# A change to a kernel

A Trainium2 kernel in Tile. Each change is traced through the code before it is run; then its result is given, and at the end why.

## The inputs

From the reference program:

~~~python
kernel_name = 'mk_recurrent_d1_jaxref_r4_1ce301'
~~~

The reference program's inputs, by name, type and shape:

~~~text
L0_attn_x: float32 [2, 2048, 256]
L0_attn_W_qkv: float32 [768, 256]
L0_attn_W_proj: float32 [256, 256]
L0_attn_b_proj: float32 [256]
L0_attn_ln_gamma: float32 [256]
L0_attn_ln_beta: float32 [256]
L0_attn_spatial_centers: float32 [256, 2]
L0_ffn_wqkv: float32 [2, 256, 1536]
L0_ffn_q_scale: float32 [2, 64]
L0_ffn_k_scale: float32 [2, 64]
L0_ffn_wo: float32 [2, 512, 256]
L0_ffn_ln_g: float32 [2, 256]
L0_ffn_ln_b: float32 [2, 256]
L0_ffn_w1: float32 [2, 256, 1364]
L0_ffn_b1: float32 [2, 1364]
L0_ffn_w2: float32 [2, 682, 256]
L0_ffn_b2: float32 [2, 256]
~~~

## The kernel

This version passes the check below. Parts that the changes do not touch are left out, as marked.

~~~python
from contextlib import ExitStack
import numpy as np
import concourse.bass as bass
import concourse.tile as tile
from concourse import mybir
from concourse._compat import with_exitstack
from concourse.bass_isa import ReduceOp
from concourse.masks import make_identity
F32 = mybir.dt.float32
AF = mybir.ActivationFunctionType
ALU = mybir.AluOpType
AX = mybir.AxisListType
PSUM = bass.MemoryType.PSUM
B, N, D = 2, 2048, 256
P = 128
NT = N // P
CH = 512
NCH = N // CH
TPC = CH // P
EPS = 1e-5
NG, GH, HD, HP = 4, 4, 16, 32
NC_SP = 256
DEPTH, H2, HD2, INNER = 2, 8, 64, 512
HID = 682
NM = (HID + P - 1) // P
MASKED = -1e30
@with_exitstack
def gated_recurrent_kernel(ctx: ExitStack, tc: tile.TileContext, t: dict, out: bass.AP):
    nc = tc.nc
    xf = t["x"].rearrange("b n d -> (b n) d")
    x_ch = xf.rearrange("(c t p) d -> c p t d", t=TPC, p=P)
    out_ch = out.rearrange("b n d -> (b n) d").rearrange("(c t p) d -> c p t d", t=TPC, p=P)
    const = ctx.enter_context(tc.tile_pool(name="const", bufs=1))
    ident = const.tile([P, P], F32, name="ident")
    make_identity(nc, ident)
    eps_t = const.tile([P, 1], F32, name="eps_t")
    nc.gpsimd.memset(eps_t, EPS)
    mean_w = const.tile([P, P], F32, name="mean_w")
    nc.gpsimd.memset(mean_w, 1.0 / D)
    vecs = const.tile([P, DEPTH, 2 * NM + 6], F32, name="vecs")
    nc.scalar.dma_start(vecs, t["vecs"])
    b2_row = const.tile([P, D], F32, name="b2_row")
    nc.scalar.dma_start(b2_row, t["b2"][DEPTH - 1 : DEPTH, :].to_broadcast([P, D]))
    xA = [const.tile([P, 2, N + 1], F32, name=f"xA{b}") for b in range(B)]
    for b in range(B):
        nc.gpsimd.memset(xA[b][:, :, 0:1], 0.0)
    dram = ctx.enter_context(tc.tile_pool(name="dram", bufs=1, space=bass.MemoryType.DRAM))
    s_out = [dram.tile([P, TPC, D], F32, name=f"s_out{c}") for c in range(B * NCH)]
    with tc.tile_pool(name="s", bufs=1) as sp:
        s_all = sp.tile([P, B * NT, D], F32, name="s_all")
        norms(tc, t, xA, s_all, ident, eps_t, x_ch)
        global_attention(tc, t, xA, s_all, s_out, ident)
    ffn_branch(tc, t, xA, s_out, ident, eps_t, mean_w, vecs, b2_row, x_ch, out_ch)
def norms(tc, t, xA, s_all, ident, eps_t, x_ch):
    nc = tc.nc
    with tc.tile_pool(name="ln", bufs=2) as lp, tc.tile_pool(name="ln1", bufs=1) as lp1, tc.tile_pool(
        name="ln_ps", bufs=4, space=PSUM
    ) as lps:
        gam = lp1.tile([P, D], F32, name="gam")
        nc.scalar.dma_start(gam, t["ln_gamma"][None, :].to_broadcast([P, D]))
        bet = lp1.tile([P, D], F32, name="bet")
        nc.scalar.dma_start(bet, t["ln_beta"][None, :].to_broadcast([P, D]))
        bpr = lp1.tile([P, D], F32, name="bpr")
        nc.scalar.dma_start(bpr, t["b_proj"][None, :].to_broadcast([P, D]))
        nc.vector.tensor_add(bet, bet, bpr)
        def stats(src, c, tag):
            mv = lp.tile([P, TPC, 2], F32, tag=f"mv{tag}", name=f"mv{tag}_{c}")
            for i in range(TPC):
                st = lp.tile([P, 6], F32, tag=f"st{tag}", name=f"st{tag}_{c}_{i}", bufs=4)
                nc.vector.bn_stats(st, src[:, i, :])
                nc.vector.bn_aggr(mv[:, i, :], st)
            rs = lp.tile([P, TPC], F32, tag=f"rs{tag}", name=f"rs{tag}_{c}")
            nc.scalar.activation(rs, mv[:, :, 1], AF.Sqrt, bias=eps_t)
            nc.vector.reciprocal(rs, rs)
            return mv, rs
        for c in range(B * NCH):
            b, cc = divmod(c, NCH)
            xt = lp.tile([P, TPC, D], F32, tag="xt", name=f"xt_{c}", bufs=3)
            nc.sync.dma_start(xt, x_ch[c])
            mv, rs = stats(xt, c, "a")
            xn = lp.tile([P, TPC, D], F32, tag="xn", name=f"xn_{c}")
            for i in range(TPC):
                nc.vector.tensor_scalar(
                    xn[:, i, :], xt[:, i, :], mv[:, i, 0:1], rs[:, i : i + 1], ALU.subtract, ALU.mult
                )
            for k in range(2):
                pt = lps.tile([P, CH], F32, tag="pt", name=f"pt_{c}_{k}")
                for i in range(TPC):
                    nc.tensor.transpose(pt[:, i * P : (i + 1) * P], xn[:, i, k * P : (k + 1) * P], ident)
                nc.scalar.copy(xA[b][:, k, 1 + cc * CH : 1 + (cc + 1) * CH], pt)
            mv, rs = stats(xn, c, "b")
            sl = s_all[:, c * TPC : (c + 1) * TPC, :]
            for i in range(TPC):
                nc.vector.tensor_scalar(
                    sl[:, i, :], xn[:, i, :], mv[:, i, 0:1], rs[:, i : i + 1], ALU.subtract, ALU.mult
                )
            nc.gpsimd.tensor_mul(sl, sl, gam[:, None, :].to_broadcast([P, TPC, D]))
            nc.gpsimd.tensor_add(sl, sl, bet[:, None, :].to_broadcast([P, TPC, D]))
def spatial_bias(tc, t, pool):
    nc = tc.nc
    bias = pool.tile([P, 2, NC_SP], F32, name="bias")
    bias_last = pool.tile([1, NC_SP], F32, name="bias_last")
    with tc.tile_pool(name="sb", bufs=1) as sp:
        cb = sp.tile([P, NC_SP, 2], F32, name="cb")
        nc.sync.dma_start(
            cb.rearrange("p n c -> p (n c)"),
            t["centers"].rearrange("n c -> (n c)")[None, :].to_broadcast([P, 2 * NC_SP]),
        )
        cp = sp.tile([P, 3, 2], F32, name="cp")
        nc.gpsimd.memset(cp, 0.0)
        nc.sync.dma_start(cp[1:P, 0, :], t["centers"][0 : P - 1, :])
        nc.sync.dma_start(cp[:, 1, :], t["centers"][P - 1 : 2 * P - 1, :])
        nc.sync.dma_start(cp[0:1, 2, :], t["centers"][2 * P - 1 : 2 * P, :])
        dy = sp.tile([P, NC_SP], F32, name="dy")
        for kt in range(3):
            rows = P if kt < 2 else 1
            d = bias[:, kt, :] if kt < 2 else bias_last
            nc.vector.tensor_scalar(d, cb[:rows, :, 0], cp[:rows, kt, 0:1], None, ALU.subtract)
            nc.vector.tensor_mul(d, d, d)
            nc.vector.tensor_scalar(dy[:rows], cb[:rows, :, 1], cp[:rows, kt, 1:2], None, ALU.subtract)
            nc.vector.tensor_mul(dy[:rows], dy[:rows], dy[:rows])
            nc.vector.tensor_add(d, d, dy[:rows])
            nc.scalar.activation(d, d, AF.Sqrt)
        nc.vector.memset(bias[0:1, 0, :], 0.0)
        mx = sp.tile([P, 1], F32, name="mx")
        nc.vector.tensor_reduce(mx, bias.rearrange("p k n -> p (k n)"), AX.X, ALU.max)
        mx1 = sp.tile([1, 1], F32, name="mx1")
        nc.vector.tensor_reduce(mx1, bias_last, AX.X, ALU.max)
        nc.vector.tensor_max(mx[0:1], mx[0:1], mx1)
        mxa = sp.tile([P, 1], F32, name="mxa")
        nc.gpsimd.partition_all_reduce(mxa, mx, P, ReduceOp.max)
        on = sp.tile([P, 1], F32, name="on")
        nc.vector.tensor_scalar(on, mxa, 1e-6, -0.1, ALU.is_gt, ALU.mult)
        co = sp.tile([P, 1], F32, name="co")
        nc.vector.tensor_scalar_max(co, mxa, 1e-6)
        nc.vector.reciprocal(co, co)
        nc.vector.tensor_mul(co, co, on)
        nc.vector.tensor_scalar_mul(bias, bias, co)
        nc.vector.tensor_scalar_mul(bias_last, bias_last, co[0:1])
    return bias, bias_last
PATTERN = (
    "S0 S3 P1 P2 S0 P3 V V P2 P0 S3 S1 P1 P0 S3 S2 P1 S0 S2 P3 X P3 P0 S1 S2 X S1 P0 P2 S3 S1 S0 P2 P3 V V P1 S2"
).split()
SPAN = 4
LEAD = 4
LAG = 2
NB = 4
def global_attention(tc, t, xA, s_all, s_out, ident):
    nc = tc.nc
    with ExitStack() as ctx:
        cp = ctx.enter_context(tc.tile_pool(name="ga_c", bufs=1))
        bias, bias_last = spatial_bias(tc, t, cp)
        p2 = ctx.enter_context(tc.tile_pool(name="ga_2", bufs=2))
        psr = ctx.enter_context(tc.tile_pool(name="ps_r", bufs=1, space=PSUM))
        w = {}
        for n in ("wq", "wk", "wv"):
            w[n] = cp.tile([P, 2, NG * P], F32, name=n)
            nc.scalar.dma_start(w[n], t[n])
        wp = cp.tile([P, NG, D], F32, name="wp")
        nc.scalar.dma_start(wp, t["wp"])
        ones = cp.tile([P, 2 * P + 1], F32, name="ones")
        nc.scalar.dma_start(ones, t["ones"])
        ones_row, ones_col = ones[:, P : 2 * P], ones[:, 2 * P :]
        negm = [cp.tile([P, TPC * GH, HP], F32, name=f"negm{i}") for i in range(2)]
        for m in negm:
            nc.gpsimd.memset(m, 0.0)
        ctx.enter_context(tc.manual_schedule())
        units = [(b, g, qc) for b in range(B) for g in range(NG) for qc in range(NCH)]
        groups = [(b, g) for b in range(B) for g in range(NG)]
        turn = {"s": 0, "p": 0}
        def bank(name, shape=(P, CH), ring="s"):
            turn[ring] += 1
            return psr.tile(list(shape), F32, tag=f"{ring}{turn[ring] % NB}", name=name)
        qkv = {}
        def open_group(gi):
            b, g = groups[gi]
            qkv[gi] = (
                p2.tile([P, N], F32, tag="qT", name=f"qT_{b}_{g}"),
                p2.tile([P, N], F32, tag="kT", name=f"kT_{b}_{g}"),
                p2.tile([P, NT, P], F32, tag="v", name=f"v_{b}_{g}"),
            )
        def prep_qk(gi, n, c):
            b, g = groups[gi]
            dst = qkv[gi][0 if n == "wq" else 1][:, c * CH : (c + 1) * CH]
            ps = bank(f"pp_{b}_{g}_{c}_{n}")
            for k in range(2):
                nc.tensor.matmul(
                    ps, w[n][:, k, g * P : (g + 1) * P], xA[b][:, k, 1 + c * CH : 1 + (c + 1) * CH],
                    start=(k == 0), stop=(k == 1),
                )
            if n == "wq":
                nc.scalar.activation(dst, ps, AF.Copy, scale=HD ** -0.5)
            else:
                nc.scalar.activation(dst, ps, AF.Identity, bias=ones_col)
        def prep_v(gi, c):
            b, g = groups[gi]
            ps = bank(f"pv_{b}_{g}_{c}", (P, TPC, P))
            for i in range(TPC):
                at = 1 + c * CH + i * P
                for k in range(2):
                    nc.tensor.matmul(
                        ps[:, i, :], xA[b][:, k, at : at + P], w["wv"][:, k, g * P : (g + 1) * P],
                        start=(k == 0), stop=(k == 1),
                    )
            nc.vector.tensor_add(
                qkv[gi][2][:, c * TPC : (c + 1) * TPC, :], ps, ones_row[:, None, :].to_broadcast([P, TPC, P])
            )
        def prep_pieces(gi):
            return (
                [lambda: open_group(gi)]
                + [(lambda c=c: prep_qk(gi, "wk", c)) for c in range(NCH)]
                + [(lambda c=c: prep_qk(gi, "wq", c)) for c in range(NCH)]
                + [(lambda c=c: prep_v(gi, c)) for c in range(NCH)]
            )
        mxs, qas = {}, {}
        taken = [0] * GH
        def max_piece(j):
            n, at = divmod(taken[j], TPC * NCH)
            if n >= len(units):
                return
            taken[j] += 1
            i, c = divmod(at, NCH)
            b, g, qc = units[n]
            qT, kT, _ = qkv[b * NG + g]
            if n not in mxs:
                mxs[n] = p2.tile([P, TPC * GH, NCH], F32, tag="mx", name=f"mx_{n}")
            rows = slice(j * HP, (j + 1) * HP)
            ps = bank(f"pm_{n}_{i}_{c}_{j}", ring="p")
            q0 = qc * CH + i * P
            nc.tensor.matmul(
                ps, qT[rows, q0 : q0 + P], kT[rows, c * CH : (c + 1) * CH], start=True, stop=True
            )
            nc.vector.tensor_reduce(mxs[n][:, i * GH + j, c : c + 1], ps, AX.X, ALU.max)
            if all(x >= (n + 1) * TPC * NCH for x in taken):
                nc.vector.tensor_reduce(negm[n % 2][:, :, HD : HD + 1], mxs[n], AX.X, ALU.max, negate=True)
                others.insert(0, lambda: augment(n))
        def augment(n):
            b, g, qc = units[n]
            nm = negm[n % 2]
            ps = bank(f"pn_{n}")
            for i in range(TPC):
                nc.tensor.transpose(
                    ps[:, i * P : (i + 1) * P],
                    nm[:, i * GH : (i + 1) * GH, :].rearrange("p j d -> p (j d)"),
                    ident,
                )
            qas[n] = p2.tile([P, CH], F32, tag="qa", name=f"qa_{n}")
            nc.vector.tensor_add(qas[n], qkv[b * NG + g][0][:, qc * CH : (qc + 1) * CH], ps)
        es = {}
        scored = [0] * GH
        summed = [0]
        pos, os = {}, {}
        def score_piece(j):
            n, kt = divmod(scored[j], NT)
            if n >= len(units):
                return
            scored[j] += 1
            b, g, qc = units[n]
            kT = qkv[b * NG + g][1]
            rows = slice(j * HP, (j + 1) * HP)
            ps = bank(f"ps_{n}_{kt}_{j}")
            nc.tensor.matmul(ps, kT[rows, kt * P : (kt + 1) * P], qas[n][rows, :], start=True, stop=True)
            if qc == 0 and kt < 3:
                bt = bias[:, kt, :] if kt < 2 else bias_last
                m = bt.shape[0]
                nc.vector.tensor_add(ps[:m, 1 : 1 + NC_SP], ps[:m, 1 : 1 + NC_SP], bt)
            e = p2.tile([P, CH], F32, tag="e", name=f"e_{n}_{kt}_{j}", bufs=20)
            nc.scalar.activation(e, ps, AF.Exp)
            es[n, kt, j] = e
        def sum_piece():
            n, kt = divmod(summed[0] - LAG, NT)
            summed[0] += 1
            if n < 0 or n >= len(units):
                return
            b, g, qc = units[n]
            v = qkv[b * NG + g][2]
            if kt % 2 == 0:
                pos[n] = bank(f"po_{n}_{kt}", ring="p")
            for j in range(GH):
                nc.tensor.matmul(
                    pos[n][j * HP : (j + 1) * HP, :], v[:, kt, j * HP : (j + 1) * HP], es.pop((n, kt, j)),
                    start=(kt % 2 == 0), stop=(kt % 2 == 1),
                )
            if kt == 1:
                os[n] = p2.tile([P, CH], F32, tag="o", name=f"o_{n}")
                nc.scalar.copy(os[n], pos.pop(n))
            elif kt % 2 == 1:
                part = p2.tile([P, CH], F32, tag="part", name=f"part_{n}_{kt}", bufs=3)
                nc.scalar.copy(part, pos.pop(n))
                nc.gpsimd.tensor_add(os[n], os[n], part)
            if kt == NT - 1:
                after.append(lambda: others.insert(0, lambda: sums(n, os.pop(n))))
        def sums(n, o):
            ps = bank(f"pd_{n}", (P, TPC, P))
            for i in range(TPC):
                nc.tensor.transpose(ps[:, i, :], o[:, i * P : (i + 1) * P], ident)
            rd = p2.tile([P, TPC, GH, 1], F32, tag="rd", name=f"rd_{n}")
            nc.vector.reciprocal(
                rd, ps.rearrange("p i (j d) -> p i j d", d=HP)[:, :, :, HD : HD + 1]
            )
            rb = p2.tile([P, TPC, GH, HP], F32, tag="rb", name=f"rb_{n}", bufs=1)
            nc.gpsimd.tensor_copy(rb, rd.to_broadcast([P, TPC, GH, HP]))
            others.insert(0, lambda: normalize(n, o, rb))
        def normalize(n, o, rb):
            ps = bank(f"pr_{n}")
            for i in range(TPC):
                nc.tensor.transpose(
                    ps[:, i * P : (i + 1) * P], rb[:, i].rearrange("p j d -> p (j d)"), ident
                )
            nc.vector.tensor_mul(o, o, ps)
            others[:0] = [lambda: project(n, o, 0), lambda: project(n, o, 2)]
        def project(n, o, i):
            b, g, qc = units[n]
            ps = bank(f"px_{n}_{i}", (P, 2, D))
            for ii in range(2):
                nc.tensor.matmul(
                    ps[:, ii, :], o[:, (i + ii) * P : (i + ii + 1) * P], wp[:, g, :], start=True, stop=True
                )
            at = b * NT + qc * TPC + i
            nc.vector.tensor_add(s_all[:, at : at + 2, :], s_all[:, at : at + 2, :], ps)
            if g == NG - 1 and i:
                nc.sync.dma_start(s_out[b * NCH + qc], s_all[:, at - 2 : at + 2, :])
        others, after = [], []
        for f in prep_pieces(0):
            f()
        for _ in range(TPC * NCH + LEAD):
            for j in range(GH):
                max_piece(j)
        while others:
            others.pop(0)()
        periods = len(units) * NT // SPAN + 1
        prep_from = {}
        for n, (b, g, qc) in enumerate(units):
            gi = b * NG + g
            if qc == 0 and gi + 1 < len(groups):
                prep_from[n * NT // SPAN + 1] = gi + 1
        prep = []
        for at in range(periods + 1):
            if at in prep_from:
                prep = prep_pieces(prep_from[at])
                prep.pop(0)()
            for f in after:
                f()
            after.clear()
            for op in PATTERN:
                if op[0] == "P":
                    max_piece(int(op[1]))
                elif op[0] == "S":
                    score_piece(int(op[1]))
                elif op == "V":
                    sum_piece()
                elif others:
                    others.pop(0)()
                elif prep:
                    prep.pop(0)()
        for f in after:
            f()
        while others:
            others.pop(0)()
def ffn_branch(tc, t, xA, s_out, ident, eps_t, mean_w, vecs, b2_row, x_ch, out_ch):
    nc = tc.nc
    with ExitStack() as ctx:
        cp = ctx.enter_context(tc.tile_pool(name="ff_c", bufs=1))
        pool = ctx.enter_context(tc.tile_pool(name="ff", bufs=2))
        psr = ctx.enter_context(tc.tile_pool(name="ps_f", bufs=1, space=PSUM))
        mask = cp.tile([P, 2 * P], F32, name="mask")
        nc.gpsimd.memset(mask, 0.0)
        nc.gpsimd.affine_select(
            out=mask[:, :P], in_=mask[:, :P], compare_op=ALU.is_ge, fill=MASKED, base=0,
            pattern=[[1, P]], channel_multiplier=-1,
        )
        nc.gpsimd.affine_select(
            out=mask[:, P:], in_=mask[:, P:], compare_op=ALU.is_ge, fill=MASKED, base=0,
            pattern=[[-1, P]], channel_multiplier=1,
        )
        mhalf = cp.tile([P, H2], F32, name="mhalf")
        nc.gpsimd.memset(mhalf, -0.5)
        ctx.enter_context(tc.manual_schedule())
        turn = [0]
        def bank(name, shape=(P, CH)):
            turn[0] += 1
            return psr.tile(list(shape), F32, tag=f"f{turn[0] % 8}", name=name)
        later = []
        def soon(n, f):
            later.append([n, f])
        def piece(f):
            f()
            for x in later:
                x[0] -= 1
            due = [x for x in later if x[0] < 0]
            later[:] = [x for x in later if x[0] >= 0]
            for _, g in due:
                g()
        W = {}
        def load_scales(l):
            sc = cp.tile([P, 2, 2, HD2], F32, tag="sc", name=f"sc_{l}")
            hf = HD2 // 2
            for i, n in enumerate(("q_scale", "k_scale")):
                row = t[n][l : l + 1, :]
                nc.sync.dma_start(sc[:, 0, i, :], row.to_broadcast([P, HD2]))
                nc.sync.dma_start(sc[:, 1, i, :hf], row[:, hf:].to_broadcast([P, hf]))
                nc.sync.dma_start(sc[:, 1, i, hf:], row[:, :hf].to_broadcast([P, hf]))
            W["sc"] = sc
        def load_tables(l, cc):
            for i in range(2):
                x = cp.tile([P, TPC, 2, HD2], F32, tag=f"rt{i}_{cc}", name=f"rt{i}_{l}_{cc}")
                nc.sync.dma_start(x, t["rot"][:, i, cc * TPC : (cc + 1) * TPC])
                xr = x.rearrange("p t q d -> p t (q d)")
                nc.gpsimd.tensor_mul(
                    xr, xr,
                    W["sc"][:, i].rearrange("p q d -> p (q d)")[:, None, :].to_broadcast([P, TPC, 2 * HD2]),
                )
                W["rt", i, cc] = x
        def load_qkv(l):
            W["qkv"] = cp.tile([P, 2, 3 * INNER], F32, tag="wqkv", name=f"wqkv_{l}")
            for k in range(2):
                nc.sync.dma_start(W["qkv"][:, k, :], t["wqkv"][l, k * P : (k + 1) * P, :])
        def load_o(l):
            W["o"] = cp.tile([P, INNER // P, D], F32, tag="wo", name=f"wo_{l}")
            nc.sync.dma_start(W["o"], t["wo"][l].rearrange("(c p) n -> p c n", p=P))
        def load_1(l):
            W["1"] = cp.tile([P, 2, 2 * HID], F32, tag="w1", name=f"w1_{l}")
            for k in range(2):
                nc.sync.dma_start(W["1"][:, k, :], t["w1"][l, k * P : (k + 1) * P, :])
        def load_2(l):
            W["2"] = cp.tile([P, NM, D], F32, tag="w2", name=f"w2_{l}")
            full = HID // P
            nc.sync.dma_start(
                W["2"][:, :full, :], t["w2"][l, : full * P, :].rearrange("(m p) n -> p m n", p=P)
            )
            nc.sync.dma_start(W["2"][: HID - full * P, full, :], t["w2"][l, full * P :, :])
        held = {}
        def residual(kind, b, cc, k, ps, col):
            at = 1 + cc * CH
            n = CH if k == 0 or cc == NCH - 1 else CH - 1
            x = xA[b][:, k, at : at + CH]
            if n < CH:
                h = pool.tile([P, 1], F32, tag=f"held{kind}{b}", name=f"held{kind}_{b}_{cc}")
                nc.vector.scalar_tensor_tensor(h, ps[:, n:], col, x[:, n:], ALU.add, ALU.add)
                held[kind, b] = (cc, h)
            nc.vector.scalar_tensor_tensor(x[:, :n], ps[:, :n], col, x[:, :n], ALU.add, ALU.add)
        def release(kind, b):
            if (kind, b) in held:
                cc, h = held.pop((kind, b))
                at = (cc + 1) * CH
                nc.vector.tensor_copy(xA[b][:, 1, at : at + 1], h)
        slots = [(l, b, cc) for l in range(DEPTH) for cc in range(NCH) for b in range(B)]
        st = {}
        kvs = {}
        oTs = {}
        def a_project(s, i, n):
            l, b, cc = slots[s]
            nm = f"{s}_{i}_{n}"
            ti = cc * TPC + i
            ps = bank(f"pp_{nm}")
            for k in range(2):
                at = ti * P + (1 if k == 0 else 0)
                nc.tensor.matmul(
                    ps, xA[b][:, k, at : at + P], W["qkv"][:, k, n * INNER : (n + 1) * INNER],
                    start=(k == 0), stop=(k == 1),
                )
            if n == 2:
                v = pool.tile([P, INNER], F32, tag=f"v{b}", name=f"v_{nm}", bufs=3)
                nc.scalar.copy(v, ps)
                kvs[l, b, ti, "v"] = v
                if i == 0:
                    soon(0, lambda: release("a", b))
                return
            if n == 0:
                st[s, i] = {"ss": pool.tile([P, 2, H2], F32, tag="ss", name=f"ss_{nm}"), "rot": []}
            S = st[s, i]
            sq = pool.tile([P, INNER], F32, tag="sqq", name=f"sqq_{nm}")
            nc.scalar.activation(sq, ps, AF.Square)
            rot = pool.tile([P, H2, HD2], F32, tag=f"rot{n}", name=f"rot_{nm}")
            swp = pool.tile([P, H2, HD2], F32, tag="swp", name=f"swp_{nm}")
            src = ps.rearrange("p (h d) -> p h d", d=HD2)
            hf = HD2 // 2
            tcs, tsn = (W["rt", x, cc][:, i, n, None, :] for x in range(2))
            nc.vector.tensor_mul(rot, src, tcs.to_broadcast([P, H2, HD2]))
            nc.vector.tensor_mul(swp[..., :hf], src[..., hf:], tsn[..., :hf].to_broadcast([P, H2, hf]))
            nc.vector.tensor_mul(swp[..., hf:], src[..., :hf], tsn[..., hf:].to_broadcast([P, H2, hf]))
            nc.gpsimd.tensor_add(rot, rot, swp)
            S["rot"].append(rot)
            def norm():
                nc.vector.tensor_reduce(
                    S["ss"][:, n, :], sq.rearrange("p (h d) -> p h d", d=HD2), AX.X, ALU.add
                )
                rn = pool.tile([P, H2], F32, tag="rn", name=f"rn_{nm}")
                nc.vector.tensor_scalar_max(rn, S["ss"][:, n, :], 1e-24)
                nc.gpsimd.tensor_tensor(rn, rn, mhalf, ALU.pow)
                nc.gpsimd.tensor_mul(rot, rot, rn[:, :, None].to_broadcast([P, H2, HD2]))
            soon(1, norm)
        def a_turn(s, i, n):
            l, b, cc = slots[s]
            ti = cc * TPC + i
            nm = f"{s}_{i}_{n}"
            rf = st[s, i]["rot"][n].rearrange("p h d -> p (h d)")
            ps = bank(f"pt_{nm}", (P, 4, P))
            for c in range(4):
                nc.tensor.transpose(ps[:, c, :], rf[:, c * P : (c + 1) * P], ident)
            x = pool.tile([P, 4, P], F32, tag="qT" if n == 0 else f"kT{b}", name=f"xT_{nm}")
            if n == 0:
                nc.scalar.copy(x, ps)
                st[s, i]["qT"] = x
            else:
                nc.vector.tensor_copy(x, ps)
                kvs[l, b, ti, "k"] = x
        def parts_of(s, i):
            l, b, cc = slots[s]
            ti = cc * TPC + i
            return [(pa, ti - 1 + pa) for pa in range(2) if ti - 1 + pa >= 0]
        def a_scores(s, i, hb):
            l, b, cc = slots[s]
            S = st[s, i]
            parts = parts_of(s, i)
            lo = parts[0][0] * P
            pss = [bank(f"ps_{s}_{i}_{hb}_{r}", (P, 2, 2 * P)) for r in range(2)]
            for x in range(2):
                for pa, kt in parts:
                    for r in range(2):
                        rows = slice(r * HD2, (r + 1) * HD2)
                        nc.tensor.matmul(
                            pss[r][:, x, pa * P : (pa + 1) * P], S["qT"][rows, 2 * hb + x, :],
                            kvs[l, b, kt, "k"][rows, 2 * hb + x, :], start=True, stop=True,
                        )
            if hb == 0:
                S["mx"] = pool.tile([P, 2, 2, 2], F32, tag="wmx", name=f"wmx_{s}_{i}")
                S["ls"] = pool.tile([P, 2, 2, 2], F32, tag="wls", name=f"wls_{s}_{i}")
                S["sm"] = {}
            mx, ls = S["mx"], S["ls"]
            for r in range(2):
                sm = pool.tile([P, 2, 2 * P], F32, tag="sm", name=f"sm_{s}_{i}_{hb}_{r}", bufs=6)
                S["sm"][hb, r] = sm
                for x in range(2):
                    nc.vector.tensor_tensor_reduce(
                        sm[:, x, lo:], pss[r][:, x, lo:], mask[:, lo:], -1.0, 3e38, ALU.add, ALU.min,
                        mx[:, hb, r, x : x + 1],
                    )
            def weights():
                for r in range(2):
                    sm = S["sm"][hb, r]
                    for x in range(2):
                        nc.scalar.activation(
                            sm[:, x, lo:], sm[:, x, lo:], AF.Exp, scale=-1.0,
                            bias=mx[:, hb, r, x : x + 1], accum_out=ls[:, hb, r, x : x + 1],
                        )
            def normalize():
                nc.vector.reciprocal(ls[:, hb], ls[:, hb])
                for r in range(2):
                    sm = S["sm"][hb, r][:, :, lo:]
                    nc.gpsimd.tensor_mul(sm, sm, ls[:, hb, r, :, None].to_broadcast([P, 2, 2 * P - lo]))
            soon(0, weights)
            soon(1, normalize)
        def a_weights(s, i, hb):
            S = st[s, i]
            parts = parts_of(s, i)
            p0 = parts[0][0]
            for r in range(2):
                ps = bank(f"pw_{s}_{i}_{hb}_{r}", (P, 2, 2, P))
                for x in range(2):
                    for pa, _ in parts:
                        nc.tensor.transpose(
                            ps[:, x, pa, :], S["sm"][hb, r][:, x, pa * P : (pa + 1) * P], ident
                        )
                pT = pool.tile([P, 2, 2, P], F32, tag="pT", name=f"pT_{s}_{i}_{hb}_{r}", bufs=4)
                if r == 0:
                    nc.scalar.copy(pT[:, :, p0:, :], ps[:, :, p0:, :])
                else:
                    nc.vector.tensor_copy(pT[:, :, p0:, :], ps[:, :, p0:, :])
                S["pT", hb, r] = pT
        def a_sums(s, i, hb):
            l, b, cc = slots[s]
            S = st[s, i]
            parts = parts_of(s, i)
            if hb == 0:
                S["po"] = bank(f"po_{s}_{i}", (P, 4, P))
            for x in range(2):
                c = 2 * hb + x
                for pa, kt in parts:
                    for r in range(2):
                        h = 2 * c + r
                        nc.tensor.matmul(
                            S["po"][r * HD2 : (r + 1) * HD2, c, :],
                            kvs[l, b, kt, "v"][:, h * HD2 : (h + 1) * HD2], S["pT", hb, r][:, x, pa, :],
                            start=(pa == parts[0][0]), stop=(pa == 1),
                        )
            if hb == 1:
                if i == 0:
                    oTs[s] = pool.tile([P, INNER // P, CH], F32, tag="oT", name=f"oT_{s}", bufs=1)
                nc.scalar.copy(oTs[s][:, :, i * P : (i + 1) * P], S["po"])
                del st[s, i]
        def a_out(s, k):
            l, b, cc = slots[s]
            ps = bank(f"px_{s}_{k}")
            for c in range(INNER // P):
                nc.tensor.matmul(
                    ps, W["o"][:, c, k * P : (k + 1) * P], oTs[s][:, c, :],
                    start=(c == 0), stop=(c == INNER // P - 1),
                )
            residual("a", b, cc, k, ps, 0.0)
        fs = {}
        def f_mean(s):
# ... lines 603 to 607 left out
            hc = pool.tile([P, 2, CH], F32, tag="hc", name=f"hc_{s}")
# ... lines 609 to 611 left out
            sq = pool.tile([P, 2, CH], F32, tag="sq", name=f"sq_{s}", bufs=1)
            fs[s] = {"hc": hc, "sq": sq, "u": []}
            soon(0, lambda: nc.scalar.activation(sq, hc, AF.Square))
        def f_var(s):
# ... lines 616 to 620 left out
            rs = pool.tile([P, CH], F32, tag="rs", name=f"rs_{s}", bufs=1)
            def scale():
                nc.scalar.activation(rs, pw, AF.Sqrt, bias=eps_t)
                nc.vector.reciprocal(rs, rs)
                V = vecs[:, l, :]
                for k in range(2):
                    c0 = 2 * NM + k
                    nc.vector.tensor_mul(hc[:, k, :], hc[:, k, :], rs)
                    nc.vector.tensor_scalar(
                        hc[:, k, :], hc[:, k, :], V[:, c0 : c0 + 1], V[:, c0 + 2 : c0 + 3], ALU.mult, ALU.add
                    )
            gates.append(scale)
        def f_gate(s, m, n):
            l, b, cc = slots[s]
            nm = f"{s}_{m}_{n}"
            V = vecs[:, l, :]
# ... lines 637 to 644 left out
            if n == 1:
                gl = pool.tile([P, CH], F32, tag="gl", name=f"gl_{nm}")
                nc.scalar.activation(gl[:mw], ps[:mw], AF.Gelu, bias=V[:mw, NM + m : NM + m + 1])
                fs[s]["gl"] = gl
            else:
                u = pool.tile([P, CH], F32, tag="u", name=f"u_{nm}", bufs=9)
# ... lines 651 to 654 left out
        def f_out(s, k, part):
            l, b, cc = slots[s]
            F = fs[s]
            V = vecs[:, l, :]
# ... lines 659 to 671 left out
            if part == 0:
                F["py"] = bank(f"pz_{s}_{k}", (P, 2, D))
                F["s"] = pool.tile([P, 2, D], F32, tag="s", name=f"s_{s}_{k}")
                F["x"] = pool.tile([P, 2, D], F32, tag="x", name=f"x_{s}_{k}")
                F["y"] = pool.tile([P, 2, D], F32, tag="y", name=f"y_{s}_{k}")
# ... lines 677 to 692 left out
                nc.vector.tensor_add(y, F["py"], b2_row[:, None, :].to_broadcast([P, 2, D]))
                def gate():
                    nc.scalar.activation(y, y, AF.Silu)
                    nc.gpsimd.tensor_mul(y, y, ys)
                    nc.gpsimd.tensor_add(y, y, yx)
                    nc.sync.dma_start(out_ch[b * NCH + cc][:, 2 * k : 2 * k + 2, :], y)
# ... lines 699 to 704 left out
        for cc in range(1, NCH):
# ... lines 706 to 735 left out
                def run(q, n=1):
                    for _ in range(n):
                        if q:
                            piece(q.pop(0))
# ... lines 740 to 774 left out
def _padded_heads(w):
    wt = np.zeros((D, NG * GH, HP), w.dtype)
    wt[:, :, :HD] = w.T.reshape(D, NG * GH, HD)
    return np.ascontiguousarray(wt.reshape(2, P, NG * P).transpose(1, 0, 2))
# ... lines 779 to 792 left out
def _ones():
    one = np.zeros((P, 2 * P + 1), np.float32)
    rows = np.arange(P)
    mark = rows % HP == HD
    one[:, :P] = mark[:, None] & (rows[:, None] // HP == rows[None, :] // HP)
    one[:, P : 2 * P] = mark[None, :]
    one[:, 2 * P] = mark
    return one
# ... lines 801 to 834 left out
def kernel(**inputs):
# ... lines 836 to 839 left out
    for name, a in _layout(inputs).items():
        arrays[f"in_{name}_dram"] = a
        args[name] = nc.dram_tensor(
            f"in_{name}_dram", a.shape, mybir.dt.from_np(a.dtype), kind="ExternalInput"
        ).ap()
    out = nc.dram_tensor("out_0_dram", (B, N, D), F32, kind="ExternalOutput").ap()
# ... lines 846 to 850 left out
~~~

## The check

Each version is built for the chip and then run in the instruction-level simulator with its race detector on. The run must end, and the outputs must be finite and agree with the reference within bounds. A version can fail by a data race, a semaphore race, a deadlock, NaN or inf, wrong values, a read of memory that it has not written, or a refusal by the build. The simulator fills memory that was never written with NaN and refuses most reads of bytes that still belong to an earlier tile. Tile gives a tile its slot at its first write; tiles of one tag take their slots in the order in which the code first writes them, while other ready work may be reordered; a deadlock over slots is found when the kernel is built. The race detector takes semaphore waits and drains, with what follows from them, as order. Queue order serves between TensorE's matmuls and transposes, except in the row-tile case below; on another engine it does not order a compute instruction's write after an earlier compute instruction's read, whatever the distance. It also counts as data races, when nothing orders them, two engines on one PSUM bank and 32-partition quadrant, reads included; two matmuls from different row tiles of one tiling mode into one bank and quadrant; and two Pool instructions in which different Q7 cores both read or both write the same 16 partitions, the cores being counted from each operand's start partition. A wait on an engine's compute instruction covers its earlier compute instructions. Most reads of SBUF or PSUM bytes last written under another tensor's name are refused, padding included.

## Change 1, to the kernel above

~~~diff
--- before.py
+++ after.py
@@ -48,108 +48,60 @@
     s_out = [dram.tile([P, TPC, D], F32, name=f"s_out{c}") for c in range(B * NCH)]
     with tc.tile_pool(name="s", bufs=1) as sp:
         s_all = sp.tile([P, B * NT, D], F32, name="s_all")
-        norms(tc, t, xA, s_all, ident, eps_t, x_ch)
-        global_attention(tc, t, xA, s_all, s_out, ident)
+        global_attention(tc, t, xA, s_all, s_out, ident, eps_t, x_ch)
     ffn_branch(tc, t, xA, s_out, ident, eps_t, mean_w, vecs, b2_row, x_ch, out_ch)
-def norms(tc, t, xA, s_all, ident, eps_t, x_ch):
-    nc = tc.nc
-    with tc.tile_pool(name="ln", bufs=2) as lp, tc.tile_pool(name="ln1", bufs=1) as lp1, tc.tile_pool(
-        name="ln_ps", bufs=4, space=PSUM
-    ) as lps:
-        gam = lp1.tile([P, D], F32, name="gam")
-        nc.scalar.dma_start(gam, t["ln_gamma"][None, :].to_broadcast([P, D]))
-        bet = lp1.tile([P, D], F32, name="bet")
-        nc.scalar.dma_start(bet, t["ln_beta"][None, :].to_broadcast([P, D]))
-        bpr = lp1.tile([P, D], F32, name="bpr")
-        nc.scalar.dma_start(bpr, t["b_proj"][None, :].to_broadcast([P, D]))
-        nc.vector.tensor_add(bet, bet, bpr)
-        def stats(src, c, tag):
-            mv = lp.tile([P, TPC, 2], F32, tag=f"mv{tag}", name=f"mv{tag}_{c}")
-            for i in range(TPC):
-                st = lp.tile([P, 6], F32, tag=f"st{tag}", name=f"st{tag}_{c}_{i}", bufs=4)
-                nc.vector.bn_stats(st, src[:, i, :])
-                nc.vector.bn_aggr(mv[:, i, :], st)
-            rs = lp.tile([P, TPC], F32, tag=f"rs{tag}", name=f"rs{tag}_{c}")
-            nc.scalar.activation(rs, mv[:, :, 1], AF.Sqrt, bias=eps_t)
-            nc.vector.reciprocal(rs, rs)
-            return mv, rs
-        for c in range(B * NCH):
-            b, cc = divmod(c, NCH)
-            xt = lp.tile([P, TPC, D], F32, tag="xt", name=f"xt_{c}", bufs=3)
-            nc.sync.dma_start(xt, x_ch[c])
-            mv, rs = stats(xt, c, "a")
-            xn = lp.tile([P, TPC, D], F32, tag="xn", name=f"xn_{c}")
-            for i in range(TPC):
-                nc.vector.tensor_scalar(
-                    xn[:, i, :], xt[:, i, :], mv[:, i, 0:1], rs[:, i : i + 1], ALU.subtract, ALU.mult
-                )
-            for k in range(2):
-                pt = lps.tile([P, CH], F32, tag="pt", name=f"pt_{c}_{k}")
-                for i in range(TPC):
-                    nc.tensor.transpose(pt[:, i * P : (i + 1) * P], xn[:, i, k * P : (k + 1) * P], ident)
-                nc.scalar.copy(xA[b][:, k, 1 + cc * CH : 1 + (cc + 1) * CH], pt)
-            mv, rs = stats(xn, c, "b")
-            sl = s_all[:, c * TPC : (c + 1) * TPC, :]
-            for i in range(TPC):
-                nc.vector.tensor_scalar(
-                    sl[:, i, :], xn[:, i, :], mv[:, i, 0:1], rs[:, i : i + 1], ALU.subtract, ALU.mult
-                )
-            nc.gpsimd.tensor_mul(sl, sl, gam[:, None, :].to_broadcast([P, TPC, D]))
-            nc.gpsimd.tensor_add(sl, sl, bet[:, None, :].to_broadcast([P, TPC, D]))
-def spatial_bias(tc, t, pool):
+def spatial_bias(tc, t, pool, tmp, **how):
     nc = tc.nc
     bias = pool.tile([P, 2, NC_SP], F32, name="bias")
     bias_last = pool.tile([1, NC_SP], F32, name="bias_last")
-    with tc.tile_pool(name="sb", bufs=1) as sp:
-        cb = sp.tile([P, NC_SP, 2], F32, name="cb")
-        nc.sync.dma_start(
-            cb.rearrange("p n c -> p (n c)"),
-            t["centers"].rearrange("n c -> (n c)")[None, :].to_broadcast([P, 2 * NC_SP]),
-        )
-        cp = sp.tile([P, 3, 2], F32, name="cp")
-        nc.gpsimd.memset(cp, 0.0)
-        nc.sync.dma_start(cp[1:P, 0, :], t["centers"][0 : P - 1, :])
-        nc.sync.dma_start(cp[:, 1, :], t["centers"][P - 1 : 2 * P - 1, :])
-        nc.sync.dma_start(cp[0:1, 2, :], t["centers"][2 * P - 1 : 2 * P, :])
-        dy = sp.tile([P, NC_SP], F32, name="dy")
-        for kt in range(3):
-            rows = P if kt < 2 else 1
-            d = bias[:, kt, :] if kt < 2 else bias_last
-            nc.vector.tensor_scalar(d, cb[:rows, :, 0], cp[:rows, kt, 0:1], None, ALU.subtract)
-            nc.vector.tensor_mul(d, d, d)
-            nc.vector.tensor_scalar(dy[:rows], cb[:rows, :, 1], cp[:rows, kt, 1:2], None, ALU.subtract)
-            nc.vector.tensor_mul(dy[:rows], dy[:rows], dy[:rows])
-            nc.vector.tensor_add(d, d, dy[:rows])
-            nc.scalar.activation(d, d, AF.Sqrt)
-        nc.vector.memset(bias[0:1, 0, :], 0.0)
-        mx = sp.tile([P, 1], F32, name="mx")
-        nc.vector.tensor_reduce(mx, bias.rearrange("p k n -> p (k n)"), AX.X, ALU.max)
-        mx1 = sp.tile([1, 1], F32, name="mx1")
-        nc.vector.tensor_reduce(mx1, bias_last, AX.X, ALU.max)
-        nc.vector.tensor_max(mx[0:1], mx[0:1], mx1)
-        mxa = sp.tile([P, 1], F32, name="mxa")
-        nc.gpsimd.partition_all_reduce(mxa, mx, P, ReduceOp.max)
-        on = sp.tile([P, 1], F32, name="on")
-        nc.vector.tensor_scalar(on, mxa, 1e-6, -0.1, ALU.is_gt, ALU.mult)
-        co = sp.tile([P, 1], F32, name="co")
-        nc.vector.tensor_scalar_max(co, mxa, 1e-6)
-        nc.vector.reciprocal(co, co)
-        nc.vector.tensor_mul(co, co, on)
-        nc.vector.tensor_scalar_mul(bias, bias, co)
-        nc.vector.tensor_scalar_mul(bias_last, bias_last, co[0:1])
+    cb = tmp.tile([P, NC_SP, 2], F32, name="cb", **how)
+    nc.sync.dma_start(
+        cb.rearrange("p n c -> p (n c)"),
+        t["centers"].rearrange("n c -> (n c)")[None, :].to_broadcast([P, 2 * NC_SP]),
+    )
+    cp = pool.tile([P, 3, 2], F32, name="cp")
+    nc.gpsimd.memset(cp, 0.0)
+    nc.sync.dma_start(cp[1:P, 0, :], t["centers"][0 : P - 1, :])
+    nc.sync.dma_start(cp[:, 1, :], t["centers"][P - 1 : 2 * P - 1, :])
+    nc.sync.dma_start(cp[0:1, 2, :], t["centers"][2 * P - 1 : 2 * P, :])
+    dy = tmp.tile([P, NC_SP], F32, name="dy", **how)
+    for kt in range(3):
+        rows = P if kt < 2 else 1
+        d = bias[:, kt, :] if kt < 2 else bias_last
+        nc.vector.tensor_scalar(d, cb[:rows, :, 0], cp[:rows, kt, 0:1], None, ALU.subtract)
+        nc.vector.tensor_mul(d, d, d)
+        nc.vector.tensor_scalar(dy[:rows], cb[:rows, :, 1], cp[:rows, kt, 1:2], None, ALU.subtract)
+        nc.vector.tensor_mul(dy[:rows], dy[:rows], dy[:rows])
+        nc.vector.tensor_add(d, d, dy[:rows])
+        nc.scalar.activation(d, d, AF.Sqrt)
+    nc.vector.memset(bias[0:1, 0, :], 0.0)
+    mx = pool.tile([P, 1], F32, name="mx")
+    nc.vector.tensor_reduce(mx, bias.rearrange("p k n -> p (k n)"), AX.X, ALU.max)
+    mx1 = pool.tile([1, 1], F32, name="mx1")
+    nc.vector.tensor_reduce(mx1, bias_last, AX.X, ALU.max)
+    nc.vector.tensor_max(mx[0:1], mx[0:1], mx1)
+    mxa = pool.tile([P, 1], F32, name="mxa")
+    nc.gpsimd.partition_all_reduce(mxa, mx, P, ReduceOp.max)
+    on = pool.tile([P, 1], F32, name="on")
+    nc.vector.tensor_scalar(on, mxa, 1e-6, -0.1, ALU.is_gt, ALU.mult)
+    co = pool.tile([P, 1], F32, name="co")
+    nc.vector.tensor_scalar_max(co, mxa, 1e-6)
+    nc.vector.reciprocal(co, co)
+    nc.vector.tensor_mul(co, co, on)
+    nc.vector.tensor_scalar_mul(bias, bias, co)
+    nc.vector.tensor_scalar_mul(bias_last, bias_last, co[0:1])
     return bias, bias_last
 PATTERN = (
-    "S0 S3 P1 P2 S0 P3 V V P2 P0 S3 S1 P1 P0 S3 S2 P1 S0 S2 P3 X P3 P0 S1 S2 X S1 P0 P2 S3 S1 S0 P2 P3 V V P1 S2"
+    "S0 S3 P1 P2 S0 P3 V V N P2 P0 S3 S1 P1 P0 S3 S2 P1 S0 S2 P3 X N P3 P0 S1 S2 X S1 P0 P2 S3 S1 S0 P2 P3 V V N P1 S2"
 ).split()
 SPAN = 4
 LEAD = 4
 LAG = 2
 NB = 4
-def global_attention(tc, t, xA, s_all, s_out, ident):
+def global_attention(tc, t, xA, s_all, s_out, ident, eps_t, x_ch):
     nc = tc.nc
     with ExitStack() as ctx:
         cp = ctx.enter_context(tc.tile_pool(name="ga_c", bufs=1))
-        bias, bias_last = spatial_bias(tc, t, cp)
         p2 = ctx.enter_context(tc.tile_pool(name="ga_2", bufs=2))
         psr = ctx.enter_context(tc.tile_pool(name="ps_r", bufs=1, space=PSUM))
         w = {}
@@ -164,6 +116,16 @@
         negm = [cp.tile([P, TPC * GH, HP], F32, name=f"negm{i}") for i in range(2)]
         for m in negm:
             nc.gpsimd.memset(m, 0.0)
+        gam = cp.tile([P, D], F32, name="gam")
+        nc.scalar.dma_start(gam, t["ln_gamma"][None, :].to_broadcast([P, D]))
+        bet = cp.tile([P, D], F32, name="bet")
+        nc.scalar.dma_start(bet, t["ln_beta"][None, :].to_broadcast([P, D]))
+        bpr = cp.tile([P, D], F32, name="bpr")
+        nc.scalar.dma_start(bpr, t["b_proj"][None, :].to_broadcast([P, D]))
+        ep4 = cp.tile([P, TPC], F32, name="ep4")
+        nc.gpsimd.memset(ep4, EPS)
+        mhalf = cp.tile([P, TPC], F32, name="mh4")
+        nc.gpsimd.memset(mhalf, -0.5)
         ctx.enter_context(tc.manual_schedule())
         units = [(b, g, qc) for b in range(B) for g in range(NG) for qc in range(NCH)]
         groups = [(b, g) for b in range(B) for g in range(NG)]
@@ -171,6 +133,59 @@
         def bank(name, shape=(P, CH), ring="s"):
             turn[ring] += 1
             return psr.tile(list(shape), F32, tag=f"{ring}{turn[ring] % NB}", name=name)
+        def stats(src, mv, tiles):
+            for i in tiles:
+                st = p2.tile([P, 6], F32, tag="st", name="st", bufs=4)
+                nc.vector.bn_stats(st, src[:, i, :])
+                nc.vector.bn_aggr(mv[:, i, :], st)
+        def inv_std(mv, rs):
+            nc.gpsimd.tensor_add(rs, mv[:, :, 1], ep4)
+            nc.gpsimd.tensor_tensor(rs, rs, mhalf, ALU.pow)
+        def xn_pieces(c):
+            b, cc = divmod(c, NCH)
+            sl = s_all[:, c * TPC : (c + 1) * TPC, :]
+            h = {}
+            def load():
+                h["x"] = p2.tile([P, TPC, D], F32, tag="xt", name=f"xt_{c}", bufs=2)
+                nc.sync.dma_start(h["x"], x_ch[c])
+                h["mv"] = p2.tile([P, TPC, 2], F32, tag="mv", name=f"mv_{c}", bufs=2)
+                h["rs"] = p2.tile([P, TPC], F32, tag="rs", name=f"rs_{c}", bufs=2)
+            def root():
+                if b:
+                    inv_std(h["mv"], h["rs"])
+                else:
+                    nc.scalar.activation(h["rs"], h["mv"][:, :, 1], AF.Sqrt, bias=eps_t)
+                    nc.vector.reciprocal(h["rs"], h["rs"])
+            def apply(tiles):
+                for i in tiles:
+                    nc.vector.tensor_scalar(
+                        sl[:, i, :], h["x"][:, i, :], h["mv"][:, i, 0:1], h["rs"][:, i : i + 1],
+                        ALU.subtract, ALU.mult,
+                    )
+            def turn_over(k):
+                pt = bank(f"pt_{c}_{k}")
+                for i in range(TPC):
+                    nc.tensor.transpose(pt[:, i * P : (i + 1) * P], sl[:, i, k * P : (k + 1) * P], ident)
+                nc.scalar.copy(xA[b][:, k, 1 + cc * CH : 1 + (cc + 1) * CH], pt)
+            return [
+                load, lambda: stats(h["x"], h["mv"], (0, 1)), lambda: stats(h["x"], h["mv"], (2, 3)), root,
+                lambda: apply((0, 1)), lambda: apply((2, 3)),
+            ], [lambda: turn_over(0), lambda: turn_over(1)]
+        def s_pieces(c):
+            sl = s_all[:, c * TPC : (c + 1) * TPC, :]
+            h = {}
+            def first():
+                h["mv"] = p2.tile([P, TPC, 2], F32, tag="mvs", name=f"mvs_{c}", bufs=2)
+                h["rs"] = p2.tile([P, TPC], F32, tag="rss", name=f"rss_{c}", bufs=2)
+                stats(sl, h["mv"], (0, 1))
+            def rest():
+                stats(sl, h["mv"], (2, 3))
+                inv_std(h["mv"], h["rs"])
+            def apply(i):
+                x = sl[:, i, :]
+                nc.vector.scalar_tensor_tensor(x, x, h["mv"][:, i, 0:1], gam, ALU.subtract, ALU.mult)
+                nc.vector.scalar_tensor_tensor(x, x, h["rs"][:, i : i + 1], bet, ALU.mult, ALU.add)
+            return [first, rest] + [(lambda i=i: apply(i)) for i in range(TPC)]
         qkv = {}
         def open_group(gi):
             b, g = groups[gi]
@@ -321,8 +336,27 @@
             if g == NG - 1 and i:
                 nc.sync.dma_start(s_out[b * NCH + qc], s_all[:, at - 2 : at + 2, :])
         others, after = [], []
-        for f in prep_pieces(0):
-            f()
+        open_group(0)
+        firsts = [xn_pieces(c) for c in range(NCH)]
+        for c in range(2):
+            firsts[c][0].pop(0)()
+        for c in range(NCH + 1):
+            if c < NCH:
+                if c + 2 < NCH:
+                    firsts[c + 2][0].pop(0)()
+                for f in firsts[c][0] + firsts[c][1]:
+                    f()
+            if c:
+                prep_qk(0, "wk", c - 1)
+                prep_qk(0, "wq", c - 1)
+                prep_v(0, c - 1)
+        nc.vector.tensor_add(bet, bet, bpr)
+        bias, bias_last = spatial_bias(tc, t, cp, p2, tag="e", bufs=20)
+        aside = [f for c in range(NCH) for f in s_pieces(c)]
+        for c in range(NCH, 2 * NCH):
+            own, turns = xn_pieces(c)
+            aside += own + turns
+        aside += [f for c in range(NCH, 2 * NCH) for f in s_pieces(c)]
         for _ in range(TPC * NCH + LEAD):
             for j in range(GH):
                 max_piece(j)
@@ -349,6 +383,9 @@
                     score_piece(int(op[1]))
                 elif op == "V":
                     sum_piece()
+                elif op == "N":
+                    if aside:
+                        aside.pop(0)()
                 elif others:
                     others.pop(0)()
                 elif prep:
~~~

### Trace

1. Hunks in order.
 - `norms` goes, with its pools `ln`, `ln1`, `ln_ps`.
 - `spatial_bias` takes small tiles from `ga_c` and `cb`, `dy` from tag `e` of `ga_2`. It now runs under `manual_schedule`.
 - `PATTERN` gains three `N`.
 - New constants are `gam`, `bet`, `bpr`, `ep4`, `mh4`.
 - New pieces `xn_pieces` and `s_pieces` use tags `xt`, `mv`, `rs`, `mvs`, `rss`, `st` and ring `s` banks. Normalised x now lands in `s_all`.
 - The prologue interleaves chunks 0..3 with group 0's preparation. `aside` carries the rest, popped by `N`.

2. Space, in bytes per partition, rounded up to 32.
 - const: 512+32+512+160+1024+2·16416 = 35072. `s_all`: 32·256·4 = 32768. Running total 67840.
 - `ga_c`: weights 12288, `wp` 4096, `ones` 1056, `negm` 4096, three rows 3072, `ep4` and `mh4` 64, `bias` 2048, `bias_last` 1024, six small tiles 192. Sum 27936, running 95776.
 - `ga_2`: q/k/v 49152, `mx` 512, `qa` 4096, `e` 40960, `o` 4096, `part` 6144, `rd` 128, `rb` 2048, `st` 128, `xt` 8192, four small tags 256. Sum 115712.
 - Total 211488. The Trainium skill's SBUF page gives 224 KiB less 16 KiB, or about 208 KiB. That leaves about 1,300 bytes: tight, but it fits. PSUM stays at rings `s` and `p`, four banks each, with `ln_ps` gone.

3. Does the `xt` ring of two slots jam? Loads 0 and 1 run first. At c=0, `if c + 2 < NCH: firsts[c + 2][0].pop(0)()` issues the load of `xt_2` before `stats` and `apply` of `xt_0` are written. The first write of `xt_2` therefore waits for readers that stand later in the code. Those readers are `bn_stats` and `tensor_scalar` on VectorE, while the load sits on the SP queue. The readers need only the load of `xt_0`, already issued, plus `mv_0` and `rs_0`. No VectorE, ScalarE or TensorE instruction of chunk 0 needs anything behind the `xt_2` load on SP. At c=1, `xt_3` waits in the same way for `xt_1`, whose load stands before `xt_2`. Per queue there is no cycle, and the tag's first-write order 0,1,2,3 is kept. A builder that held every engine back behind one blocked write would jam here. The stated rule lets other ready work go on, so a refusal does not follow from the lines. This remains the place of most doubt.

4. Are `mv`, `rs` and `st` safe? `mv_2` is first written by `bn_aggr` in chunk 2, after chunk 0's `apply`. `st` is consumed by the next instruction. In the second batch each chunk's eight pieces run together, so at most two generations live. The repeated name `"st"` matches loop tiles sharing a tag, and the passing code already reuses names such as `px_0_0` across the two phases.

5. Who writes xA before group 0 reads it? At c=1, `prep_qk(0, "wk", c - 1)` reads columns 1..512 of `xA[0]`, both k. Those were copied by `turn_over(0)` and `turn_over(1)` at c=0. At c=4 only preparation of chunk 3 runs. `open_group(0)` precedes it all, and kT, qT and v are each filled for four chunks.

6. Does the in-place use of `s_all` keep values? `apply` writes normalised x into `sl`, and `turn_over` transposes those slices. `s_pieces` then takes statistics and writes (x−mean)·gam, then ·rs + bet. That equals the old ((x−mean)·rs)·gam + bet. `bet` receives `bpr` by `nc.vector.tensor_add(bet, bet, bpr)` before any `s_pieces` runs. The in-place write after TensorE's read is in the tile's access history, so it gets its wait.

7. Can `project` add to `s_all` before `s_pieces` overwrites or scales it? `aside` holds 4·6 + 4·8 + 4·6 = 80 pieces, with three pops a period.
 - First: chunk 0 ends at pop 6, in period 1 counting from 0. Unit 0's sums finish only around period 4, where `kt == NT - 1` queues `sums`.
 - Middle: chunk 3 ends at pop 24, in period 7; unit 3 projects after period 16.
 - Last: pop 80 falls in period 26. Units of b=1 begin at 16, period 64.
 All are far apart, and code order then fixes the dependence.

8. Is `xA[1]` ready for group 4? Its preparation starts at `n * NT // SPAN + 1` with n=12, period 49. The last `turn_over` is pop 56, in period 18. Column 0 is cleared in the const section.

9. Arithmetic of `inv_std`: `tensor_add(rs, mv[:, :, 1], ep4)` is [P,4] on both sides, then `pow` with −0.5 gives 1/sqrt(var+eps). All operands are in SBUF, so Pool may touch them. Every operand starts at partition 0, so each Q7 core reads and writes only its own 16 partitions. For b=0 the old Sqrt and `reciprocal` remain.

10. `scalar_tensor_tensor(x, x, mean, gam, subtract, mult)` has two tensor inputs and a [P,1] pointer, all from partition 0. The Trainium skill's VectorE hang rule needs SBUF inputs in different quadrants, which is not so here.

11. `cb` and `dy` in tag `e`: `cb` is 256·2·4 = 2048 bytes, the slot's size; `dy` is 1024. The DMA fills all of `cb`. `dy` is written before each read, with `rows` = 128, 128, 1. Later `e` tiles are fully written by `activation(e, ps, AF.Exp)` before reading, so neither padding nor an old name is read. Their reuse waits on the VectorE readers through the release. `cp` is memset before its DMAs, and `bias` is assigned before the first `score_piece` call.

12. PSUM sharing by `turn_over`: it takes one `s` bank, makes four transposes into disjoint columns, then one ScalarE copy. The transposes overwrite and nothing accumulates. Could an `N` split an open accumulation? Open `po` tiles live in ring `p`; `V V` covers an even and an odd kt, since LAG is 2, and `N` follows the pair. Ring `s` users close their readers inside one piece. No bank is held across the new piece.

13. Left out, among other parts, are `_layout` and part of `kernel`'s body, which supply the same arrays as before; no new key of `t` is read.

14. Weighing: no certain fault appeared. The riskiest new access is the `xt_2` load ahead of `xt_0`'s readers, closed by those readers being on VectorE with nothing behind that SP load. Next comes the margin of about 1,300 bytes. The order of `project` after `s_pieces` has wide slack. The forecast is a pass, with a slot deadlock at build as the main alternative.

Verdict before the run: it passes the check (chance of passing: 75 in 100).

### Result

The version passed the check.

## Why change 1 passed

A near version read memory that it had not written, or went out of bounds:

~~~text
RuntimeError: Attempt to read data for sbuf tensor v_0_1_785 (id: 95) accessed memory that's uninitialized
~~~

From that version to this one:

~~~diff
--- before.py
+++ after.py
@@ -356,5 +356,5 @@
         for c in range(NCH, 2 * NCH):
             own, turns = xn_pieces(c)
-            aside += own + [lambda q=turns: others.extend(q)]
+            aside += own + turns
         aside += [f for c in range(NCH, 2 * NCH) for f in s_pieces(c)]
         for _ in range(TPC * NCH + LEAD):
~~~

The easiest place to break is the supply of `X` turns. `PATTERN` has two per period, and `elif others:` is served before `elif prep:`. By hand count, periods 1 to 16 give 32 turns. Four `augment` calls and four pieces each for units 0 to 2 take 16. That leaves 16 for the 12 pieces that `prep_pieces` leaves for group 1 after `open_group`. At period 17 `prep = prep_pieces(prep_from[at])` replaces the list, and anything left in it is lost.

The line that keeps this right is `aside += own + turns`: the eight `turn_over` pieces run on `N`, which draws only on `aside`. In the near version `others.extend(q)` sends them to `others`. Six arrive by period 14, so about 10 turns remain for 12 pieces. `prep_v` pieces stand last in the list and are dropped. Later `sum_piece` reads those parts of `v`, which fits the refused read of `v_0_1_785`, the v tile of b=0, g=1. The message gives the tensor; the count of lost pieces comes from the code and is not run. The rule, every prep piece before the list is replaced, comes from the code.

On a chip. No chip run of this version is shown, and a pass in the simulator leaves that open.

The trace in hindsight. The forecast was right, but no step counted the `X` turns. Step 7 came closest to the real risk: its 80 pieces at three pops a period show that `aside` drains on `N`. Step 8 timed only group 4's data and not group 1's preparation. Step 12 is false in "`N` follows the pair": two of the three do, the middle one stands after an `X` (`P3 X N P3`); the banks are unaffected. Step 9's "For b=0 the old Sqrt and `reciprocal` remain" holds only for `root` in `xn_pieces`: `rest` in `s_pieces` calls `inv_std` for every chunk, b=0 included. Recounted and right: 211488 bytes, last `turn_over` at pop 56 in period 18; the margin is about 1,300. The pass settles step 3's doubt over the early `xt_2` load and step 2's margin under the build. Step 13 rests on left-out lines.

To carry over. When work is added to a hand-made issue schedule, count the turns of each queue against its pieces up to the point where the list is replaced, since a lower-priority list that runs short silently loses its last writes.
